# A change to a kernel

A Trainium2 kernel in Tile for eight cores. Each change is traced through the code before it is run; then its result is given, and at the end why.

## The inputs

From the reference program:

~~~python
kernel_name = 'mk_prb_d1_jaxref_r4_da2450'
~~~

The reference program's inputs, by name, type and shape, before any split over the cores:

~~~text
L0_attn_x: bfloat16 [32, 512, 256]
L0_attn_Wq: bfloat16 [256, 256]
L0_attn_bq: bfloat16 [256]
L0_attn_Wk: bfloat16 [256, 256]
L0_attn_bk: bfloat16 [256]
L0_attn_Wv: bfloat16 [256, 256]
L0_attn_bv: bfloat16 [256]
L0_attn_Wp: bfloat16 [256, 256]
L0_attn_bp: bfloat16 [256]
L0_attn_Wo: bfloat16 [256, 256]
L0_attn_bo: bfloat16 [256]
L0_attn_u: bfloat16 [1, 16, 1, 16]
L0_attn_v: bfloat16 [1, 16, 1, 16]
L0_ffn_gate_w: bfloat16 [256, 8]
L0_ffn_w1: bfloat16 [8, 256, 1024]
L0_ffn_w2: bfloat16 [8, 1024, 256]
~~~

## The kernel

This version passes the check below.

~~~python
import numpy as np
import ml_dtypes
import concourse.bass as bass
from concourse import mybir
BF = mybir.dt.bfloat16
F32 = mybir.dt.float32
U16 = mybir.dt.uint16
ACTF = mybir.ActivationFunctionType
ALU = mybir.AluOpType
AX = mybir.AxisListType
NF = 44
KHI = 33
NR = 2 * NF - 1
NP = 88
EPS = 1e-5
def input_shard_spec():
    return {"L0_attn_x": (("core_a", "core_b", "hbm"), None, None)}
def _tables():
    idx = np.arange(128.0)
    w = 10000.0 ** (-2 * idx / 256)
    fr = np.concatenate([np.linspace(0, w[KHI], NF - KHI), w[:KHI]])
    mm = np.arange(512.0)
    E = np.concatenate([np.sin(mm[:, None] * w), np.cos(mm[:, None] * w)], 1)
    m = mm - 255.5
    B = np.concatenate([np.cos(m[:, None] * fr), np.sin(m[:, None] * fr[1:])], 1)
    M = np.linalg.lstsq(B, E, rcond=1e-13)[0]
    def tab(a):
        a = a[:, None] * fr
        return np.concatenate([np.cos(a), np.sin(a[:, 1:])], 1).T
    j = np.arange(512.0)
    EL = np.zeros((96, 512))
    EU = np.zeros((96, 512))
    EL[:NR] = tab(j - 0.5)
    EU[:NR] = tab(j - 512.5)
    EL[NP] = 1.0
    EU[NP + 1] = 1.0
    b = (j[None, :] - 256.0) * fr[:, None]
    CS = np.zeros((96, 2, 512))
    CS[:NF, 0] = np.cos(b)
    CS[NF:NR, 0] = np.cos(b[1:])
    CS[:NF, 1] = -np.sin(b)
    CS[NF:NR, 1] = np.sin(b[1:])
    MX = np.zeros((256, 194))
    MX[:, :NR] = M.T
    MX[:, 96 + 1:96 + NF] = M[NF:].T
    MX[:, 96 + NF:96 + NR] = M[1:NF].T
    em1 = np.concatenate([np.cos(-256.5 * fr), np.sin(-256.5 * fr[1:])])
    MX[:, 192] = M.T @ em1
    BPI = np.zeros((1, 194))
    BPI[0, 0] = 1.0
    BPI[0, 192] = 1.0
    return EL, EU, CS, MX, BPI
def _bf(a):
    return np.ascontiguousarray(a).astype(ml_dtypes.bfloat16)
def kernel(tc, ins, outs):
    nc = tc.nc
    PS = bass.MemoryType.PSUM
    DR = bass.MemoryType.DRAM
    out = outs[0]
    xin_d = ins["L0_attn_x"]
    EL, EU, CS, MX, BPI = _tables()
    p = np.arange(128)
    ident = np.eye(128)
    iota = np.tile(np.arange(128.0)[None], (128, 1))
    mxh = _bf(MX).astype(np.float64)
    mxl = MX - mxh
    mxp = np.zeros((128, 2, 2, 194))
    for d in range(2):
        mxp[:, d, 0] = mxh[128 * d:128 * d + 128]
        mxp[:, d, 1] = mxl[128 * d:128 * d + 128]
    hm = np.zeros((128, 2, 16))
    for hf in range(2):
        for r in range(128):
            hm[r, hf, hf * 8 + r // 16] = 1.0
    bpi = np.zeros((128, 194))
    bpi[0] = BPI[0]
    c16_np = np.concatenate([ident, iota + 1.0, hm.reshape(128, -1)], 1)
    mxc_np = np.concatenate([mxp.reshape(128, -1), bpi], 1)
    O_ID, O_IO, O_HM = 0, 128, 256
    O_BP = 4 * 194
    c32_np = np.concatenate(
        [ident, ((p // 16) % 2 == 0)[:, None], ((p // 16) % 2 == 1)[:, None], p[:, None] + 1, (p != 127)[:, None]], 1
    ).astype(np.float32)
    etab_np = np.zeros((128, 4, 512))
    etab_np[0:96] = np.concatenate([EL[:, None], EU[:, None], CS], 1)
    mask_np = np.ascontiguousarray((p[:, None] > p[None, :126] + 1).astype(np.uint16))
    c16_d = nc.inline_tensor(_bf(c16_np), name="c16")
    mxc_d = nc.inline_tensor(_bf(mxc_np), name="mxc")
    c32_d = nc.inline_tensor(np.ascontiguousarray(c32_np), name="c32")
    zr_d = nc.inline_tensor(_bf(np.zeros((32, 4 * 514))), name="zrows")
    et_d = nc.inline_tensor(_bf(etab_np), name="etab")
    mk_d = nc.inline_tensor(mask_np, name="umask")
    vec, act, pool, pe, sp = nc.vector, nc.scalar, nc.gpsimd, nc.tensor, nc.sync
    with (
        tc.tile_pool(name="keep", bufs=1) as keep,
        tc.tile_pool(name="dram", bufs=1, space=DR) as dram,
    ):
        c32 = keep.tile([128, 132], F32, name="c32t")
        act.dma_start(out=c32[:], in_=c32_d[:])
        c16 = keep.tile([128, c16_np.shape[1]], BF, name="c16t")
        act.dma_start(out=c16[:], in_=c16_d[:])
        idb = c16[:, O_ID:O_ID + 128]
        iot = c16[:, O_IO:O_IO + 128]
        id32 = c32[:, 0:128]
        def wload(name, n, eng):
            t = keep.tile([128, 2, n], BF, name=name.lower() + "_w")
            eng.dma_start(out=t[:], in_=ins["L0_" + name].rearrange("(c p) n -> p c n", p=128))
            return t
        gw = wload("ffn_gate_w", 8, act)
        cols_b = keep.tile([128, 5, 2], BF, name="cols_b")
        for i, nm in enumerate(["attn_bq", "attn_bk", "attn_bv"]):
            pool.dma_start(out=cols_b[:, i, :], in_=ins["L0_" + nm].rearrange("(c p) -> p c", p=128))
        for i, nm in enumerate(["attn_u", "attn_v"]):
            pool.dma_start(out=cols_b[:, 3 + i, :],
                           in_=ins["L0_" + nm].rearrange("a h b q -> (a h b q)").rearrange("(c p) -> p c", p=128))
        NG = 16
        KL = [keep.tile([128, 4, 512], BF, name=f"KL{i}") for i in range(2)]
        KU = [keep.tile([128, 4, 512], BF, name=f"KU{i}") for i in range(2)]
        GP = [keep.tile([128, 2, 4, 514], BF, name=f"GP{i}") for i in range(2)]
        GX = [GP[i // 2][:, i % 2] for i in range(4)]
        GX += [keep.tile([128, 4, 514], BF, name=f"GX{i}")[:] for i in range(4, NG)]
        xn = keep.tile([128, 16, 256], BF, name="xn")
        qvT = keep.tile([128, 2, 2048], BF, name="qvT")
        V = keep.tile([128, 16, 16, 17], BF, name="V")
        EV = keep.tile([128, 16, 16, 17], BF, name="EV")
        E = keep.tile([128, 16, 16], BF, name="E")
        h2 = keep.tile([128, 4, 8, 256], BF, name="h2")
        pT = keep.tile([128, 4, 4, 8], F32, name="pT")
        pTb = keep.tile([128, 4, 4, 8], BF, name="pTb")
        posT = keep.tile([128, 4, 32], F32, name="posT")
        sdc = keep.tile([128, 16, 16], F32, name="sdc")
        ATz = keep.tile([128, 2, 2, 192], BF, name="ATz")
        bo_r = keep.tile([1, 256], BF, name="bo_r")
        ones = keep.tile([128, 128], BF, name="ones")
        vec.memset(ones[:], 1.0)
        qu_d = dram.tile([256, 2048], BF, name="qu_d")
        k_d = dram.tile([256, 2048], BF, name="k_d")
        pos_d = dram.tile([32, 512], BF, name="pos_d")
        y_d = [dram.tile([512, 256], BF, name=f"y_d{b}") for b in range(3)]
        r_d = [dram.tile([8, 128 * 1024], BF, name=f"r_d{b}") for b in range(3)]
        with (
            tc.tile_pool(name="pro", bufs=1) as pro,
            tc.tile_pool(name="prt", bufs=3) as prt,
            tc.tile_pool(name="pps", bufs=3, space=PS) as pps,
            tc.tile_pool(name="pps1", bufs=1, space=PS) as pps1,
        ):
            x_sb = pro.tile([128, 16, 256], BF, name="x_sb")
            for b in range(4):
                sp.dma_start(out=x_sb[:, 4 * b:4 * b + 4, :],
                             in_=xin_d[b].rearrange("(t p) d -> p t d", p=128))
            wq = wload("attn_Wq", 256, sp)
            wk = wload("attn_Wk", 256, sp)
            wv = wload("attn_Wv", 256, sp)
            wp = wload("attn_Wp", 256, sp)
            wo = wload("attn_Wo", 256, sp)
            brow = keep.tile([1, 2, 256], BF, name="brow")
            sp.dma_start(out=brow[:, 0, :], in_=ins["L0_attn_bp"].rearrange("(a n) -> a n", a=1))
            sp.dma_start(out=brow[:, 1, :], in_=ins["L0_attn_bo"].rearrange("(a n) -> a n", a=1))
            umask = keep.tile([128, 126], U16, name="umask_t")
            sp.dma_start(out=umask[:], in_=mk_d[:])
            cst = keep.tile([96, 2, 512], BF, name="cst")
            sp.dma_start(out=cst[:], in_=et_d[0:96, 2:4, :])
            warm = pro.tile([128, 1], F32, name="warm")
            act.activation(warm[:], ones[:, 0:1], ACTF.Exp)
            mxc = pro.tile([128, mxc_np.shape[1]], BF, name="mxc_t")
            sp.dma_start(out=mxc[:], in_=mxc_d[:])
            mhalf = pro.tile([128, 16], F32, name="mhalf")
            pool.memset(mhalf[:], -0.5)
            mv = pro.tile([128, 16, 2], F32, name="mv")
            rstd = pro.tile([128, 16], F32, name="rstd")
            xT = pro.tile([128, 2, 2048], BF, name="xT")
            xnT = pro.tile([128, 2, 2048], BF, name="xnT")
            man = tc.manual_schedule(engines={mybir.EngineType.DVE, mybir.EngineType.Pool})
            man.__enter__()
            cols = pro.tile([128, 5, 2], F32, name="cols")
            pool.tensor_copy(cols[:], cols_b[:])
            bqu = pro.tile([128, 2], F32, name="bqu")
            bqv = pro.tile([128, 2], F32, name="bqv")
            pool.tensor_tensor(bqu[:], cols[:, 0, :], cols[:, 3, :], op=ALU.add)
            pool.tensor_tensor(bqv[:], cols[:, 0, :], cols[:, 4, :], op=ALU.add)
            def flip(src, dst, b):
                for d in range(2):
                    tp = pps.tile([128, 512], BF, name="tp", tag="tp", bufs=2)
                    for t in range(4):
                        pe.transpose(tp[:, t * 128:(t + 1) * 128],
                                     src[:, 4 * b + t, d * 128:(d + 1) * 128], idb)
                    act.copy(dst[:, d, b * 512:(b + 1) * 512], tp[:])
            gs = pps1.tile([128, 8], F32, name="gs", tag="m2")
            for d in range(2):
                pe.matmul(gs[:], ones[:], gw[:, d, :], start=(d == 0), stop=(d == 1))
            gss = pro.tile([128, 8], F32, name="gss")
            act.copy(gss[:], gs[:])
            zp = pps1.tile([128, 16, 8], F32, name="zp", tag="m1")
            for b in range(4):
                for t in range(4 * b, 4 * b + 4):
                    st = prt.tile([128, 6], F32, name="st")
                    vec.bn_stats(st[:], x_sb[:, t, :])
                    vec.bn_aggr(mv[:, t, :], st[:])
                bs = slice(4 * b, 4 * b + 4)
                vec.tensor_scalar(rstd[:, bs], mv[:, bs, 1], EPS, None, op0=ALU.add)
                pool.tensor_tensor(rstd[:, bs], rstd[:, bs], mhalf[:, bs], op=ALU.pow)
                flip(x_sb, xT, b)
                for t in range(4 * b, 4 * b + 4):
                    for d in range(2):
                        pe.matmul(zp[:, t, :], xT[:, d, t * 128:(t + 1) * 128], gw[:, d, :],
                                  start=(d == 0), stop=(d == 1))
            mean = mv[:, :, 0]
            z = pro.tile([128, 16, 8], F32, name="z")
            B168 = [128, 16, 8]
            vec.tensor_tensor(z[:], mean.unsqueeze(2).broadcast_to(B168),
                              gss[:].unsqueeze(1).broadcast_to(B168), op=ALU.mult)
            vec.tensor_tensor(z[:], zp[:], z[:], op=ALU.subtract)
            vec.tensor_tensor(z[:], z[:], rstd[:].unsqueeze(2).broadcast_to(B168), op=ALU.mult)
            zm = pro.tile([128, 16], F32, name="zm")
            vec.tensor_reduce(zm[:], z[:], axis=AX.X, op=ALU.max)
            vec.tensor_tensor(z[:], z[:], zm[:].unsqueeze(2).broadcast_to(B168), op=ALU.subtract)
            act.activation(z[:], z[:], ACTF.Exp)
            zs = pro.tile([128, 16], F32, name="zs")
            vec.tensor_reduce(zs[:], z[:], axis=AX.X, op=ALU.add)
            zr = pro.tile([128, 16], F32, name="zr")
            vec.reciprocal(zr[:], zs[:])
            vec.tensor_tensor(pT[:].rearrange("p t b e -> p b t e"), z[:].rearrange("p (b t) e -> p b t e", b=4),
                              zr[:].rearrange("p (b t) -> p b t", b=4).unsqueeze(3).broadcast_to([128, 4, 4, 8]),
                              op=ALU.mult)
            pool.tensor_copy(pTb[:], pT[:])
            pool.memset(V[:, :, :, 16:17], 1.0)
            for i in range(NG):
                pool.memset(GX[i][96:128, :, 0:1], 0.0)
                sp.dma_start(out=GX[i][64:96].rearrange("p h t -> p (h t)"), in_=zr_d[:])
            ptp = pps1.tile([32, 512], F32, name="ptp", tag="m3")
            for t in range(4):
                pe.transpose(ptp[:, t * 128:(t + 1) * 128], pT[:, t].rearrange("p b e -> p (b e)"), id32)
            pr = pro.tile([32, 512], F32, name="pr")
            act.copy(pr[:], ptp[:])
            one_r = pro.tile([32, 512], F32, name="one_r")
            pool.memset(one_r[:], 1.0)
            quT = pro.tile([128, 2, 2048], BF, name="quT")
            kT = pro.tile([128, 2, 2048], BF, name="kT")
            def project(c):
                cs = slice(c * 512, (c + 1) * 512)
                flip(xn, xnT, c)
                for hf in range(2):
                    hs = slice(hf * 128, (hf + 1) * 128)
                    pq = pps.tile([128, 512], F32, name="pq", tag="pq")
                    for d in range(2):
                        pe.matmul(pq[:], wq[:, d, hs], xnT[:, d, cs], start=(d == 0), stop=(d == 1))
                    act.activation(quT[:, hf, cs], pq[:], ACTF.Identity, bias=bqu[:, hf:hf + 1])
                    act.activation(qvT[:, hf, cs], pq[:], ACTF.Identity, bias=bqv[:, hf:hf + 1])
                    pk = pps.tile([128, 512], F32, name="pk", tag="pq")
                    for d in range(2):
                        pe.matmul(pk[:], wk[:, d, hs], xnT[:, d, cs], start=(d == 0), stop=(d == 1))
                    act.activation(kT[:, hf, cs], pk[:], ACTF.Identity, bias=cols[:, 1, hf:hf + 1])
                    sp.dma_start(out=qu_d[hs, cs], in_=quT[:, hf, cs])
                    sp.dma_start(out=k_d[hs, cs], in_=kT[:, hf, cs])
                for t in range(4 * c, 4 * c + 4, 2):
                    pv = pps.tile([128, 2, 256], F32, name="pv", tag="pq")
                    for k in range(2):
                        for d in range(2):
                            pe.matmul(pv[:, k, :], xnT[:, d, (t + k) * 128:(t + k + 1) * 128], wv[:, d, :],
                                      start=(d == 0), stop=(d == 1))
                    act.copy(V[:, t:t + 2, :, 0:16], pv[:].rearrange("p k (h q) -> p k h q", q=16))
            def pos_proj():
                at_f = pro.tile([128, 2, 193], F32, name="at_f")
                for hf in range(2):
                    pa = pps1.tile([128, 194], F32, name="pa", tag="m2")
                    n = 0
                    for d in range(2):
                        for lo in range(2):
                            o = (d * 2 + lo) * 194
                            pe.matmul(pa[:], wp[:, d, hf * 128:(hf + 1) * 128], mxc[:, o:o + 194],
                                      start=(n == 0), stop=False)
                            n += 1
                    pe.matmul(pa[:], brow[0:1, 0, hf * 128:(hf + 1) * 128], mxc[0:1, O_BP:O_BP + 194],
                              start=False, stop=True)
                    act.copy(at_f[:, hf, :], pa[:, 0:193])
                    for par in range(2):
                        pool.tensor_scalar(ATz[:, hf, par, :], at_f[:, hf, 0:192], c32[:, 128 + par:129 + par], None,
                                           op0=ALU.mult)
                pb = pps1.tile([1, 256], F32, name="pb", tag="m2")
                for d in range(2):
                    pe.matmul(pb[:], cols_b[:, 2, d:d + 1], wo[:, d, :], start=(d == 0), stop=False)
                pe.matmul(pb[:], ones[0:1, 0:1], brow[0:1, 1, :], start=False, stop=True)
                act.copy(bo_r[:], pb[:])
            wk_a = pro.tile([32, 512], F32, name="wk_a")
            m8 = None
            for r in range(16):
                src = ptp if r == 0 else wk_a
                m8 = prt.tile([32, 8], F32, name="m8")
                vec.max(m8[:], src[:])
                vec.tensor_scalar(xn[:, r, :], x_sb[:, r, :], mv[:, r, 0:1], rstd[:, r:r + 1],
                                  op0=ALU.subtract, op1=ALU.mult)
                if r < 15:
                    vec.match_replace(wk_a[:], m8[:], src[:], -1.0)
                if r % 4 == 3:
                    project(r // 4)
                    if r == 3:
                        pos_proj()
            thr = m8[:, 7:8]
            gt = pro.tile([32, 512], F32, name="gt")
            cnt = pro.tile([32, 1], F32, name="cnt")
            vec.tensor_scalar(gt[:], pr[:], thr, 0.0, op0=ALU.is_gt, op1=ALU.add, accum_out=cnt[:])
            eq = pro.tile([32, 512], F32, name="eq")
            vec.tensor_scalar(eq[:], pr[:], thr, None, op0=ALU.is_equal)
            need = pro.tile([32, 1], F32, name="need")
            vec.tensor_scalar(need[:], cnt[:], -1.0, 128.0, op0=ALU.mult, op1=ALU.add)
            ce = pro.tile([32, 512], F32, name="ce")
            vec.tensor_tensor_scan(ce[:], one_r[:], eq[:], 0.0, op0=ALU.mult, op1=ALU.add)
            vec.scalar_tensor_tensor(ce[:], ce[:], need[:], eq[:], op0=ALU.is_le, op1=ALU.mult)
            vec.tensor_tensor(gt[:], gt[:], ce[:], op=ALU.add)
            vec.tensor_tensor_scan(ce[:], one_r[:], gt[:], 0.0, op0=ALU.mult, op1=ALU.add)
            posb = pro.tile([32, 512], BF, name="posb")
            vec.tensor_tensor(posb[:], ce[:], gt[:], op=ALU.mult)
            sp.dma_start(out=pos_d[:], in_=posb[:])
            ptt = pps1.tile([128, 4, 32], BF, name="ptt", tag="m3")
            for t in range(4):
                pe.transpose(ptt[:, t, :], posb[:, t * 128:(t + 1) * 128], idb[0:32, 0:32])
            vec.tensor_copy(posT[:], ptt[:])
            man.__exit__(None, None, None)
            sp.dma_start(out=EV[0:127], in_=V[1:128])
            sp.dma_start(out=EV[127:128, 0:15], in_=V[0:1, 1:16])
            sp.dma_start(out=EV[127:128, 15:16], in_=V[0:1, 15:16])
            prd = xT
            pool.memset(prd[:, :, 2047:2048], 0.0)
            for hf in range(2):
                pool.tensor_tensor(prd[:, hf, 0:2047], quT[:, hf, 0:2047], kT[:, hf, 1:2048], op=ALU.mult)
            psn = pps1.tile([128, 16, 16], F32, name="psn", tag="m1")
            for t in range(16):
                for hf in range(2):
                    pe.matmul(psn[:, t, :], prd[:, hf, t * 128:(t + 1) * 128],
                              c16[:, O_HM + 16 * hf:O_HM + 16 * hf + 16],
                              start=(hf == 0), stop=(hf == 1))
            vec.tensor_scalar(sdc[:], psn[:], 240.0, None, op0=ALU.min)
            act.activation(E[:], sdc[:], ACTF.Exp, scale=0.25)
            E4 = E[:].rearrange("p (b t) h -> p b t h", t=4)[:, :, 3, :]
            pool.tensor_scalar(E4, E4, c32[:, 131:132], None, op0=ALU.mult)
        with (
            tc.tile_pool(name="at", bufs=2) as at,
            tc.tile_pool(name="psG", bufs=2, space=PS) as psG,
        ):
            steps = [(b, hg, hh) for b in range(4) for hg in range(4) for hh in range(4)]
            N = len(steps)
            state = {}
            def load_q(g):
                b, hg = divmod(g, 4)
                gx = GX[g % NG]
                qsrc = qu_d[hg * 64:hg * 64 + 64, b * 512:(b + 1) * 512].rearrange("(h q) t -> q h t", q=16)
                sp.dma_start(out=gx[96:112, :, 0:512], in_=qsrc)
                sp.dma_start(out=gx[112:128, :, 1:513], in_=qsrc)
            def load_k(g):
                b, hg = divmod(g, 4)
                ksrc = k_d[hg * 64:hg * 64 + 64, b * 512:(b + 1) * 512].rearrange("(h q) t -> q h t", q=16)
                sp.dma_start(out=KL[g % 2][96:112, :, :], in_=ksrc)
                sp.dma_start(out=KU[g % 2][112:128, :, :], in_=ksrc)
            def unit_mm(u):
                g, j = divmod(u, 4)
                b, hg = divmod(g, 4)
                if j == 0:
                    load_q(g)
                pr_, wch = divmod(j, 2)
                if wch == 0:
                    state["tt"] = [at.tile([NP, 2, 512], BF, name=f"tt{i}", tag=f"tt{i}") for i in range(2)]
                gas = []
                for i in range(2):
                    h = hg * 4 + pr_ + 2 * i
                    hf, r0, par = h // 8, 32 * ((h % 8) // 2), h % 2
                    ga = psG.tile([96, 512], F32, name="ga", tag="ga")
                    pe.matmul(ga[:], ATz[r0:r0 + 32, hf, par, wch * 96:wch * 96 + 96],
                              qvT[r0:r0 + 32, hf, b * 512:(b + 1) * 512], start=True, stop=True)
                    gas.append(ga)
                state["ga"] = gas
            def unit_mul(u, i):
                wch = u % 2
                vec.tensor_tensor(state["tt"][i][:, wch, :], state["ga"][i][0:NP, :], cst[0:NP, wch, :], op=ALU.mult)
            def unit_adds(u):
                g, j = divmod(u, 4)
                pr_ = j // 2
                def one(i, tt):
                    pool.tensor_tensor(GX[g % NG][0:NP, pr_ + 2 * i, 0:512], tt[:, 0, :], tt[:, 1, :], op=ALU.add)
                return [lambda i=i, tt=state["tt"][i]: one(i, tt) for i in range(2)]
            def unit(u):
                unit_mm(u)
                unit_mul(u, 0)
                unit_mul(u, 1)
                if u % 2 == 1:
                    for f in unit_adds(u):
                        f()
            adds, stores = [], []
            PRE = 56
            NU = 64
            with (
                tc.tile_pool(name="fw", bufs=2) as fw,
                tc.tile_pool(name="fs", bufs=1) as fs,
                tc.tile_pool(name="fps", bufs=1, space=PS) as fps,
                tc.tile_pool(name="fph", bufs=3, space=PS) as fph,
                tc.tile_pool(name="fpo", bufs=2, space=PS) as fpo,
                            ):
                for i in range(2):
                    for h in range(4):
                        sp.dma_start(out=KL[i][:, h, :], in_=et_d[:, 0, :])
                        sp.dma_start(out=KU[i][:, h, :], in_=et_d[:, 1, :])
                def weights(e):
                    w1 = fw.tile([128, 2, 1024], BF, name="w1")
                    sp.dma_start(out=w1[:], in_=ins["L0_ffn_w1"][e].rearrange("(c p) n -> p c n", p=128))
                    w2 = fw.tile([128, 8, 256], BF, name="w2")
                    sp.dma_start(out=w2[:], in_=ins["L0_ffn_w2"][e].rearrange("(c p) n -> p c n", p=128))
                    return w1, w2
                def sel_part(e, sel, b):
                    for t in range(4):
                        vec.tensor_scalar(sel[:, b, t, :], iot, posT[:, t, 8 * b + e:8 * b + e + 1], None,
                                          op0=ALU.is_equal)
                def gather(sel, xi, d):
                    px = fps.tile([128, 512], F32, name="px")
                    for b in range(4):
                        for t in range(4):
                            pe.matmul(px[:, b * 128:(b + 1) * 128], xn[:, 4 * b + t, d * 128:(d + 1) * 128],
                                      sel[:, b, t, :], start=(t == 0), stop=(t == 3))
                    act.copy(xi[:, d, :], px[:])
                def gates(e, sel):
                    pg = fpo.tile([128, 4], F32, name="pg", tag="po")
                    for b in range(4):
                        for t in range(4):
                            pe.matmul(pg[:, b:b + 1], sel[:, b, t, :], pTb[:, t, b, e:e + 1],
                                      start=(t == 0), stop=(t == 3))
                    g = fs.tile([128, 4], F32, name="g", bufs=2)
                    vec.tensor_copy(g[:], pg[:])
                    return g
                def experts():
                    todo_u = list(range(PRE))
                    def go():
                        if todo_u:
                            unit(todo_u.pop(0))
                    w = weights(0)
                    sel = fs.tile([128, 4, 4, 128], BF, name="sel")
                    for b in range(4):
                        sel_part(0, sel, b)
                    xi = fs.tile([128, 2, 512], BF, name="xi")
                    gather(sel, xi, 0)
                    gather(sel, xi, 1)
                    g = gates(0, sel)
                    for e in range(8):
                        w1, w2 = w
                        more = e < 7
                        if more:
                            w = weights(e + 1)
                            sel = fs.tile([128, 4, 4, 128], BF, name="sel")
                            xi2 = fs.tile([128, 2, 512], BF, name="xi")
                        for t in (2 * e, 2 * e + 1):
                            pool.tensor_tensor(EV[:, t], EV[:, t],
                                               E[:, t, :].unsqueeze(2).broadcast_to([128, 16, 17]), op=ALU.mult)
                        hid = fs.tile([128, 8, 512], BF, name="hid")
                        for f in range(8):
                            ph = fph.tile([128, 512], F32, name="ph")
                            for d in range(2):
                                pe.matmul(ph[:], w1[:, d, f * 128:(f + 1) * 128], xi[:, d, :],
                                          start=(d == 0), stop=(d == 1))
                            act.activation(hid[:, f, :], ph[:], ACTF.Gelu_apprx_tanh)
                            if f in (2, 5):
                                go()
                            if f % 2 == 0 and more:
                                sel_part(e + 1, sel, f // 2)
                        go()
                        if more:
                            gather(sel, xi2, 0)
                        for b in range(0, 4, 2):
                            po = fpo.tile([128, 2, 256], F32, name="po", tag="po")
                            for k in range(2):
                                go()
                                for f in range(8):
                                    pe.matmul(po[:, k, :], hid[:, f, (b + k) * 128:(b + k + 1) * 128], w2[:, f, :],
                                              start=(f == 0), stop=(f == 7))
                            for k in range(2):
                                act.activation(h2[:, b + k, e, :], po[:, k, :], ACTF.Copy, scale=g[:, b + k:b + k + 1])
                            if b == 0 and more:
                                gather(sel, xi2, 1)
                                g2 = gates(e + 1, sel)
                        if more:
                            xi, g = xi2, g2
                ET = mybir.EngineType
                with tc.manual_schedule(engines={ET.PE, ET.DVE, ET.Activation, ET.Pool}):
                    experts()
            with (
                tc.tile_pool(name="rc", bufs=1) as rc,
                tc.tile_pool(name="psS", bufs=4, space=PS) as psS,
                tc.tile_pool(name="psU", bufs=1, space=PS) as psU,
                tc.tile_pool(name="psA", bufs=1, space=PS) as psA,
            ):
                every = [GP[k][:].rearrange("p a h c -> p (a h c)")[:, 0:4096]
                         .rearrange("p (r t d) -> p r t d", r=8, t=2) for k in range(2)]
                PT = [rc.tile([128, 8 + 2048], BF, name=f"PT{i}") for i in range(3)]
                for i in range(3):
                    vec.memset(PT[i][:, 0:8], 0.0)
                xr = rc.tile([128, 16, 256], BF, name="xr")
                for b in range(4):
                    sp.dma_start(out=xr[:, 4 * b:4 * b + 4, :],
                                 in_=xin_d[b].rearrange("(t p) d -> p t d", p=128))
                def stage_u(n):
                    b, hg, hh = steps[n]
                    if hh == 0 and n + 4 < N:
                        load_k(n // 4 + 1)
                    ku, gx = KU[(n // 4) % 2], GX[(n // 4) % NG]
                    U = psU.tile([128, 4, 126], F32, name="U", tag="U")
                    for t in range(4):
                        c = 128 * t
                        pe.matmul(U[:, t, :], ku[:, hh, c:c + 128], gx[:, hh, c + 1:c + 127], start=True, stop=True)
                    state["U", n] = U
                def stage_s(n):
                    b, hg, hh = steps[n]
                    kl, ku, gx = KL[(n // 4) % 2], KU[(n // 4) % 2], GX[(n // 4) % NG]
                    stage_u(n)
                    U = state.pop(("U", n))
                    pt = PT[n % 3]
                    u = PRE + n
                    for t in range(4):
                        c = 128 * t
                        S = psS.tile([128, 512], F32, name="S", tag="S")
                        if t > 0:
                            pe.matmul(S[:, 0:c], ku[:, hh, c:c + 128], gx[:, hh, 1:c + 1], start=True, stop=False,
                                      skip_group_check=True)
                        pe.matmul(S[:, c:512], kl[:, hh, c:c + 128], gx[:, hh, c:512], start=(t == 0), stop=True,
                                  skip_group_check=True)
                        vec.copy_predicated(S[:, c:c + 126], umask[:], U[:, t, :])
                        act.activation(pt[:, 8 + 512 * t:8 + 512 * t + 512], S[:], ACTF.Exp, scale=0.25)
                    if u < NU:
                        unit_mm(u)
                        unit_mul(u, 0)
                        unit_mul(u, 1)
                    if adds:
                        adds.pop(0)()
                    if u < NU and u % 2 == 1:
                        adds.extend(unit_adds(u))
                    pa = pt[:, 7:7 + 129]
                    dg = bass.AP(pa.tensor, pa.offset, [list(pa.ap[0]), [640, 4], [1, 129]])
                    pool.affine_select(dg, dg, [[0, 4], [1, 129]], ALU.not_equal, 0.0, base=0, channel_multiplier=-1)
                def stage_o(n):
                    b, hg, hh = steps[n]
                    h = hg * 4 + hh
                    pt = PT[n % 3]
                    if hh == 0:
                        av = state["av"] = psA.tile([128, 4, 4, 17], F32, name="av", tag="av")
                        for s in range(4):
                            pe.matmul(av[:, s], idb, EV[:, 4 * b + s, 4 * hg:4 * hg + 4, :],
                                      start=(s == 0), stop=False, skip_group_check=True)
                    av = state["av"]
                    for t in range(4):
                        for s in range(4):
                            o = 8 + 512 * t + 128 * s
                            pe.matmul(av[:, s, hh, :], pt[:, o:o + 128], V[:, 4 * b + t, h, :],
                                      start=False, stop=(t == 3), skip_group_check=True)
                    if hh == 3:
                        if hg == 0:
                            state["ctx", b] = rc.tile([128, 4, 256], BF, name="ctx", bufs=2)
                        ctx = state["ctx", b]
                        rec = at.tile([128, 4, 4], F32, name="rec")
                        vec.reciprocal(rec[:], av[:, :, :, 16])
                        vec.tensor_tensor(
                            ctx[:, :, hg * 64:hg * 64 + 64].rearrange("p s (h q) -> p s h q", q=16),
                            av[:, :, :, 0:16], rec[:].unsqueeze(3).broadcast_to([128, 4, 4, 16]), op=ALU.mult)
                def prep_sel(b):
                    pbc = rc.tile([128, 8, 512], BF, name="pbc", bufs=1)
                    sp.dma_start(out=pbc[:], in_=pos_d[8 * b:8 * b + 8, :].rearrange("(a e) t -> a e t", a=1)
                                 .broadcast_to([128, 8, 512]))
                    state["pbc"] = pbc
                def part_sel(k):
                    if k == 0:
                        state["selT"] = rc.tile([128, 8, 512], BF, name="selT", bufs=1)
                    vec.tensor_scalar(state["selT"][:, 2 * k:2 * k + 2, :], state["pbc"][:, 2 * k:2 * k + 2, :],
                                      c32[:, 130:131], None, op0=ALU.is_equal)
                def out_t(b, hf):
                    if hf == 0:
                        state["cT"] = rc.tile([128, 2, 512], BF, name="cT", bufs=1)
                    ctx, cT = state["ctx", b], state["cT"]
                    tp = psG.tile([128, 512], BF, name="tpc", tag="ga")
                    for s in range(4):
                        pe.transpose(tp[:, s * 128:(s + 1) * 128], ctx[:, s, hf * 128:(hf + 1) * 128], idb)
                    act.copy(cT[:, hf, :], tp[:])
                def out_s(b, s):
                    if s == 0:
                        state["y"] = rc.tile([128, 4, 256], BF, name="y", bufs=1)
                    po = psG.tile([128, 256], F32, name="po2", tag="ga")
                    cT = state["cT"]
                    for hf in range(2):
                        pe.matmul(po[:], cT[:, hf, s * 128:(s + 1) * 128], wo[:, hf, :], start=(hf == 0),
                                  stop=(hf == 1))
                    vec.tensor_tensor(state["y"][:, s, :], po[:], state["y0", b][:, s, :], op=ALU.add)
                def pre_a(b, s):
                    if s == 0:
                        state["y0", b] = rc.tile([128, 4, 256], F32, name="y0", bufs=2)
                    po = state["po"] = psG.tile([128, 256], F32, name="po2", tag="ga")
                    pe.matmul(po[:], ones[0:1, :], bo_r[:], start=True, stop=False)
                    for e in range(4):
                        pe.matmul(po[:], state["selT"][:, e, s * 128:(s + 1) * 128], h2[:, b, e, :], start=False,
                                  stop=False)
                def pre_b(b, s):
                    po = state["po"]
                    for e in range(4, 8):
                        pe.matmul(po[:], state["selT"][:, e, s * 128:(s + 1) * 128], h2[:, b, e, :], start=False,
                                  stop=(e == 7))
                    vec.tensor_tensor(state["y0", b][:, s, :], po[:], xr[:, 4 * b + s, :], op=ALU.add)
                def send(b):
                    y = state["y"]
                    if b < 3:
                        sp.dma_start(out=y_d[b][:].rearrange("(t p) d -> p t d", p=128), in_=y[:])
                        with tc.collective(replica_groups=[list(range(8))], shared_outs=[r_d[b][:]], sems=1) as cc:
                            (recv,) = cc.sems
                            inc = cc.remote_dma_broadcast_einops(
                                r_d[b][:].flatten(), y_d[b][:].flatten(), remote_sem=recv, repeat="R c -> S (R c)")
                            cc.wait_inc(recv, inc, acquire=[r_d[b][:]])
                        stores.extend(
                            lambda r=r: sp.dma_start(out=out[4 * r + b].flatten().rearrange("(p c) -> p c", p=16),
                                                     in_=r_d[b][r].rearrange("(p c) -> p c", p=16))
                            for r in range(8))
                        return
                    with tc.collective(replica_groups=[list(range(8))], shared_outs=[every[0], every[1]],
                                       sems=2) as cc:
                        for k in range(2):
                            cc.remote_dma_broadcast_einops(
                                every[k].rearrange("p r t d -> p r (t d)"),
                                y[:, 2 * k:2 * k + 2, :].rearrange("p t d -> p (t d)"),
                                remote_sem=cc.sems[k], repeat="R p f -> S p R f")
                        for k in range(2):
                            cc.wait_inc(cc.sems[k], 16, acquire=[every[k]])
                    ov = out.rearrange("(r b) (k t p) d -> b k p r t d", b=4, k=2, p=128)
                    for k in range(2):
                        for r in range(8):
                            (sp if r % 2 else act).dma_start(out=ov[b][k][:, r], in_=every[k][:, r])
                ET = mybir.EngineType
                with tc.manual_schedule(engines={ET.PE, ET.DVE, ET.Activation, ET.Pool, ET.SP}):
                    load_k(0)
                    prep_sel(0)
                    for n in range(N):
                        stage_s(n)
                        if n > 1:
                            stage_o(n - 2)
                        b, k = divmod(n, 16)
                        for _ in range(2 if b == 3 else 1):
                            if stores and (k >= 11 or k < 4):
                                stores.pop(0)()
                        if 4 <= k < 8:
                            part_sel(k - 4)
                        if b > 0 and k == 2:
                            out_t(b - 1, 1)
                        if b > 0 and k in (3, 4):
                            out_s(b - 1, 2 * k - 6)
                            out_s(b - 1, 2 * k - 5)
                        if b > 0 and k == 5:
                            send(b - 1)
                        if 8 <= k:
                            (pre_b if k % 2 else pre_a)(b, (k - 8) // 2)
                        if k == 15:
                            out_t(b, 0)
                            if b < 3:
                                prep_sel(b + 1)
                    stage_o(N - 2)
                    stage_o(N - 1)
                    out_t(3, 1)
                    for s in range(4):
                        out_s(3, s)
                    send(3)
                    while stores:
                        stores.pop(0)()
~~~

## The check

Each version is built for the chip and then run in the instruction-level simulator with its race detector on. The run must end, and the outputs must be finite and agree with the reference within bounds. A version can fail by a data race, a semaphore race, a deadlock, NaN or inf, wrong values, a read of memory that it has not written, or a refusal by the build. The simulator fills memory that was never written with NaN and refuses most reads of bytes that still belong to an earlier tile. Tile gives a tile its slot at its first write; tiles of one tag take their slots in the order in which the code first writes them, while other ready work may be reordered; a deadlock over slots is found when the kernel is built.

## Change 1, to the kernel above

~~~diff
--- before.py
+++ after.py
@@ -223,9 +223,8 @@
                               zr[:].rearrange("p (b t) -> p b t", b=4).unsqueeze(3).broadcast_to([128, 4, 4, 8]),
                               op=ALU.mult)
             pool.tensor_copy(pTb[:], pT[:])
-            pool.memset(V[:, :, :, 16:17], 1.0)
             for i in range(NG):
-                pool.memset(GX[i][96:128, :, 0:1], 0.0)
+                vec.memset(GX[i][96:128, :, 0:1], 0.0)
                 sp.dma_start(out=GX[i][64:96].rearrange("p h t -> p (h t)"), in_=zr_d[:])
             ptp = pps1.tile([32, 512], F32, name="ptp", tag="m3")
             for t in range(4):
@@ -281,20 +280,34 @@
                     pe.matmul(pb[:], cols_b[:, 2, d:d + 1], wo[:, d, :], start=(d == 0), stop=False)
                 pe.matmul(pb[:], ones[0:1, 0:1], brow[0:1, 1, :], start=False, stop=True)
                 act.copy(bo_r[:], pb[:])
+            for c in range(4):
+                for t in range(4 * c, 4 * c + 4):
+                    pool.tensor_scalar(xn[:, t, :], x_sb[:, t, :], mv[:, t, 0:1], rstd[:, t:t + 1],
+                                       op0=ALU.subtract, op1=ALU.mult)
+                project(c)
+            pos_proj()
+            pool.memset(V[:, :, :, 16:17], 1.0)
             wk_a = pro.tile([32, 512], F32, name="wk_a")
             m8 = None
             for r in range(16):
                 src = ptp if r == 0 else wk_a
                 m8 = prt.tile([32, 8], F32, name="m8")
                 vec.max(m8[:], src[:])
-                vec.tensor_scalar(xn[:, r, :], x_sb[:, r, :], mv[:, r, 0:1], rstd[:, r:r + 1],
-                                  op0=ALU.subtract, op1=ALU.mult)
                 if r < 15:
                     vec.match_replace(wk_a[:], m8[:], src[:], -1.0)
-                if r % 4 == 3:
-                    project(r // 4)
-                    if r == 3:
-                        pos_proj()
+            prd = xT
+            pool.memset(prd[:, :, 2047:2048], 0.0)
+            psn = pps1.tile([128, 16, 16], F32, name="psn", tag="m1")
+            for c in range(4):
+                lo, hi = max(512 * c - 1, 0), 512 * c + 511
+                for hf in range(2):
+                    pool.tensor_tensor(prd[:, hf, lo:hi], quT[:, hf, lo:hi], kT[:, hf, lo + 1:hi + 1], op=ALU.mult)
+            for t in range(16):
+                for hf in range(2):
+                    pe.matmul(psn[:, t, :], prd[:, hf, t * 128:(t + 1) * 128],
+                              c16[:, O_HM + 16 * hf:O_HM + 16 * hf + 16],
+                              start=(hf == 0), stop=(hf == 1))
+            act.copy(sdc[:], psn[:])
             thr = m8[:, 7:8]
             gt = pro.tile([32, 512], F32, name="gt")
             cnt = pro.tile([32, 1], F32, name="cnt")
@@ -319,20 +332,6 @@
             sp.dma_start(out=EV[0:127], in_=V[1:128])
             sp.dma_start(out=EV[127:128, 0:15], in_=V[0:1, 1:16])
             sp.dma_start(out=EV[127:128, 15:16], in_=V[0:1, 15:16])
-            prd = xT
-            pool.memset(prd[:, :, 2047:2048], 0.0)
-            for hf in range(2):
-                pool.tensor_tensor(prd[:, hf, 0:2047], quT[:, hf, 0:2047], kT[:, hf, 1:2048], op=ALU.mult)
-            psn = pps1.tile([128, 16, 16], F32, name="psn", tag="m1")
-            for t in range(16):
-                for hf in range(2):
-                    pe.matmul(psn[:, t, :], prd[:, hf, t * 128:(t + 1) * 128],
-                              c16[:, O_HM + 16 * hf:O_HM + 16 * hf + 16],
-                              start=(hf == 0), stop=(hf == 1))
-            vec.tensor_scalar(sdc[:], psn[:], 240.0, None, op0=ALU.min)
-            act.activation(E[:], sdc[:], ACTF.Exp, scale=0.25)
-            E4 = E[:].rearrange("p (b t) h -> p b t h", t=4)[:, :, 3, :]
-            pool.tensor_scalar(E4, E4, c32[:, 131:132], None, op0=ALU.mult)
         with (
             tc.tile_pool(name="at", bufs=2) as at,
             tc.tile_pool(name="psG", bufs=2, space=PS) as psG,
@@ -444,9 +443,6 @@
                             w = weights(e + 1)
                             sel = fs.tile([128, 4, 4, 128], BF, name="sel")
                             xi2 = fs.tile([128, 2, 512], BF, name="xi")
-                        for t in (2 * e, 2 * e + 1):
-                            pool.tensor_tensor(EV[:, t], EV[:, t],
-                                               E[:, t, :].unsqueeze(2).broadcast_to([128, 16, 17]), op=ALU.mult)
                         hid = fs.tile([128, 8, 512], BF, name="hid")
                         for f in range(8):
                             ph = fph.tile([128, 512], F32, name="ph")
@@ -454,25 +450,27 @@
                                 pe.matmul(ph[:], w1[:, d, f * 128:(f + 1) * 128], xi[:, d, :],
                                           start=(d == 0), stop=(d == 1))
                             act.activation(hid[:, f, :], ph[:], ACTF.Gelu_apprx_tanh)
-                            if f in (2, 5):
+                            if f < 2 and more:
+                                sel_part(e + 1, sel, 2 * f)
+                                sel_part(e + 1, sel, 2 * f + 1)
+                            if f in (4, 7):
                                 go()
-                            if f % 2 == 0 and more:
-                                sel_part(e + 1, sel, f // 2)
-                        go()
                         if more:
                             gather(sel, xi2, 0)
                         for b in range(0, 4, 2):
                             po = fpo.tile([128, 2, 256], F32, name="po", tag="po")
                             for k in range(2):
-                                go()
                                 for f in range(8):
                                     pe.matmul(po[:, k, :], hid[:, f, (b + k) * 128:(b + k + 1) * 128], w2[:, f, :],
                                               start=(f == 0), stop=(f == 7))
+                                go()
                             for k in range(2):
                                 act.activation(h2[:, b + k, e, :], po[:, k, :], ACTF.Copy, scale=g[:, b + k:b + k + 1])
-                            if b == 0 and more:
-                                gather(sel, xi2, 1)
-                                g2 = gates(e + 1, sel)
+                            if b == 0:
+                                if more:
+                                    gather(sel, xi2, 1)
+                                    g2 = gates(e + 1, sel)
+                                go()
                         if more:
                             xi, g = xi2, g2
                 ET = mybir.EngineType
@@ -627,6 +625,15 @@
                 with tc.manual_schedule(engines={ET.PE, ET.DVE, ET.Activation, ET.Pool, ET.SP}):
                     load_k(0)
                     prep_sel(0)
+                    vec.tensor_scalar(sdc[:], sdc[:], 240.0, None, op0=ALU.min)
+                    act.activation(E[:], sdc[:], ACTF.Exp, scale=0.25)
+                    E4 = E[:].rearrange("p (b t) h -> p b t h", t=4)[:, :, 3, :]
+                    vec.tensor_scalar(E4, E4, c32[:, 131:132], None, op0=ALU.mult)
+                    def ev_part(t, eng):
+                        eng.tensor_tensor(EV[:, t], EV[:, t], E[:, t, :].unsqueeze(2).broadcast_to([128, 16, 17]),
+                                          op=ALU.mult)
+                    for t in range(4):
+                        ev_part(t, vec)
                     for n in range(N):
                         stage_s(n)
                         if n > 1:
@@ -635,6 +642,8 @@
                         for _ in range(2 if b == 3 else 1):
                             if stores and (k >= 11 or k < 4):
                                 stores.pop(0)()
+                        if 8 <= k < 12 and b < 3:
+                            ev_part(4 * b + k - 4, pool)
                         if 4 <= k < 8:
                             part_sel(k - 4)
                         if b > 0 and k == 2:
~~~

### Trace

**1. Hunks in order.**
- (a) The `V[..., 16:17]` memset leaves its place. The `GX` column-0 memsets move from Pool to `vec`.
- (b) `xn` is normalised on Pool in a new loop that calls `project(c)`, then come `pos_proj()` and the `V` memset. The top-k loop loses these. `prd` is computed in four chunks, then `psn` (tag `m1`) and `act.copy(sdc[:], psn[:])`.
- (c) The old `prd`/`psn`/`E` block goes.
- (d) In the experts, the Pool `EV` products go, and `sel_part` and `go()` move.
- (e) The last phase gains the `sdc` min, `E`, `E4` and `ev_part` calls, for `t` 0..3 on `vec` and 4..15 on Pool.

**2. Memsets.** `vec.memset(GX[i][96:128, :, 0:1], 0.0)` starts at partition 96, spans 32 partitions and writes SBUF, which VectorE may write. Readers of column 0 are `gx[:, hh, c:512]` at `c`=0. Rows 96..111 are overwritten by `load_q`, rows 112..127 keep the zero. `load_q` comes later in code and overlaps the memset, so Tile orders it. The `V` ones column is now written after the four projects; its readers are the `EV` DMAs and `stage_o`, both later in code. `project` fills only `0:16`. All 17 columns are written before the first read.

**3. `xn` on Pool.** Is `pool.tensor_scalar(xn[:, t, :], x_sb..., mv[:, t, 0:1], rstd[:, t:t + 1], ...)` legal? All operands are SBUF, the two pointer scalars are both F32, and Pool already ran `tensor_scalar` with an F32 pointer for `ATz`. `c`=0 writes `t` 0..3, `c`=1 4..7, `c`=3 12..15; `flip(xn, xnT, c)` reads exactly `4*c + t`. `mv` comes from DVE and `rstd` from Pool `pow`, all earlier in code. GPSIMD cores do not wait on each other between instructions, by the Trainium skill's GPSIMD page, but each partition of `rstd` and `xn` stays within one core, and Tile adds the semaphores anyway.

**4. Pool order.** DVE and Pool are manual until `man.__exit__`. Pool runs: `pTb`, `one_r`, sixteen `xn`, four `ATz`, `V` memset, `prd`. Can one of these wait on something behind it? `ATz` waits on `at_f`, from ACT, from `pa` on PE, from `wp`, `mxc` and `brow`: no Pool input. The `V` memset may at most wait for `act.copy(V...)`, which needs PE and `xn`, already ahead. `prd` needs `quT` and `kT`, also from the projects. `pTb` waits on DVE's `pT`, which needs `zp` and `rstd`; the four `pow` instructions are earlier on Pool. No loop.

**5. DVE order.** `z`, `pT`, sixteen `GX` memsets, then `max`/`match_replace`. `vec.max` at `r`=0 reads `ptp`, transposed from `pT`, earlier on DVE. `m8` has 3 slots: at `r`=3 it takes the slot of `r`=0, whose last reader `match_replace` at `r`=0 is past. `r`=15 leaves `m8` for `thr`. DVE waits on no `project` result in this loop.

**6. PSUM tags.** `m1`: `zp` then `psn`. `zp`'s last reader is `vec.tensor_tensor(z[:], zp[:], z[:], ...)`, before `pT`; `psn` is written later. `m2`: `gs`, `pa`, `pa`, `pb`, each drained by ACT without needing its successor. `m3`: `ptp` is read by DVE at `r`=0 and by `act.copy(pr[:], ptp[:])`; `ptt` follows `posb`. The bank sum is 2+3+1+1+1 = 8, unchanged. Each `psn` column group is two matmuls with `start` on the first. A later group's `start` clears bits but not data, which is harmless once a group is complete. PE is automatic here and the printed lines do not show its ordering within the bank beyond Tile's tracking of the tile.

**7. `prd` chunks.** `lo, hi`: `c`=0 gives 0..511, `c`=1 gives 511..1023, `c`=3 gives 1535..2047 (end exclusive). The union is 0..2046 and 2047 is the memset. `kT` indexes reach 2047, the last. `prd` is `xT`, whose last readers are the `zp` matmuls; that overwrite is tracked and those matmuls do not depend on it. `act.copy(sdc[:], psn[:])` writes a `keep` tile, so the data survive the pool's close.

**8. Experts.** The count of `go()` must be 56: `f` in (4,7) gives 2, the two `k` in two `b` give 4, `b == 0` gives 1; 7×8 = 56. At `e`=7 the last one still runs, being outside `if more`. `sel_part` with `f`=0 does `b` 0,1 and `f`=1 does 2,3, so all four precede `gather(sel, xi2, 0)`.

Is one `sel` slot a trap? `sel` for `e+1` is first written at `f`=0 of `e`; the readers of the older one, `gather(...,1)` and `gates`, sit in the previous trip. `xi2` is written by ACT after the `f`=7 `ph` matmuls, the last readers of `xi`; ACT's Gelu at `f`=7 comes first in its queue.

Tag `po`: `po(b0)`, `pg`, `po(b2)`, two slots; `po(b2)` needs `po(b0)` drained by the `h2` activations, which precede it on ACT and need `g`, made a trip earlier. The next `po(b0)` needs `pg` drained by `vec.tensor_copy`. DVE reaches that copy after the multiplies of the `k`=1 unit, whose matmuls precede the gather on PE. Tag `ga` has two slots, each unit uses two and its multiplies follow before the next unit. Orders agree on PE, DVE and ACT, at `e`=0, a middle trip and 7.

**9. `E` and `EV`.** `vec.tensor_scalar(sdc...)`, `Exp`, then `E4` on `vec`, then four products. The min still precedes `Exp`, so 0.25·240 = 60 does not overflow BF16. `E4` takes `t` = 3, 7, 11, 15, before any product. `EV` is read in `stage_o(n)` with `hh`=0, at loop trip `n+2`. For `b`=0 the first read is trip 2; `EV` 0..3 are done ahead. For `b`=0, `k`=8..11 the index `4 * b + k - 4` gives 4..7; `b`=1 gives 8..11; `b`=2 gives 12..15. The first reads are trips 18, 34 and 50, after trips 11, 27 and 43. Each `t` is multiplied once. The earlier users, the `EV` DMAs, stand before in code and Tile tracks the overlap.

**10. Neighbours in the last phase.** Pool's added `ev_part` follows `affine_select` of the same trip and waits on `E` and on the `EV` DMAs; no old `EV` reader is pending for those `t`. ACT's `Exp` waits only on DVE's min, ahead of DVE's `copy_predicated`. No SBUF tile was added. New loop names `c`, `lo`, `hi` are shadowed by locals in the functions that use them.

**11. Forecast.** No fault was found. The riskiest new access is the PE read of `EV` for `b`=1, at trip 18; `if 8 <= k < 12 and b < 3:` closes it, as Pool's writes are issued by trip 11 and tracked. What remains uncertain is the build's view of the reordered manual queues. The version should pass.

Verdict before the run: it passes the check (chance of passing: 85 in 100).

### Result

The version passed the check.

## Why change 1 passed

A near version read memory that it had not written, or went out of bounds:

~~~text
concourse.bass_interp.WorkerFailure: Worker process crashed during simulation: 2 (exit code 1), 8 (exit code 1)
Worker 2 raised RuntimeError: Attempt to read data for sbuf tensor GX12_125 (id: 24) accessed memory that's partially uninitialized
(The other workers' errors are in this exception's `raised`, and on stderr.)
~~~

From that version to this one:

~~~diff
--- before.py
+++ after.py
@@ -464,6 +464,5 @@
                                     pe.matmul(po[:, k, :], hid[:, f, (b + k) * 128:(b + k + 1) * 128], w2[:, f, :],
                                               start=(f == 0), stop=(f == 7))
-                                if b == 2 or k == 0:
-                                    go()
+                                go()
                             for k in range(2):
                                 act.activation(h2[:, b + k, e, :], po[:, k, :], ACTF.Copy, scale=g[:, b + k:b + k + 1])
~~~

The easiest place to break was the count of `go()` calls. `todo_u = list(range(PRE))` holds 56 units, and `go()` pops one per call. Nothing drains the rest after `experts()`, and `stage_s` only issues `u = PRE + n`, units 56 to 63. This version makes 2 calls at `if f in (4, 7):`, 4 after the `po` matmuls and 1 under `if b == 0:`, so 7 × 8 = 56.

The near version guards the call with `if b == 2 or k == 0:`. That drops the call at `b` 0, `k` 1, leaving 6 × 8 = 48. Units 48 to 55 never run. By `g, j = divmod(u, 4)` those are `g` 12 and 13. Their `load_q(g)` and their adds into `GX[g % NG][0:NP, ...]` are missing, so GX12 and GX13 hold only the zero rows `[64:96]` and column 0 of `[96:128]`.

That fits the message "sbuf tensor GX12_125 ... partially uninitialized". The reader is likely the `U` matmul of `stage_u(48)`, the first use of that buffer; the message does not name the instruction. The deciding rule comes from the code (units issued must equal `PRE`) and the message (unwritten bytes may as a rule not be read). The unguarded `go()` keeps the count right.

On a chip. No chip run of this version is shown, and a pass in the simulator leaves that open.

The trace in hindsight. The forecast was right. Step 8 decided it: "7×8 = 56" recounts correctly and matches `PRE`. It did not follow what a shortage would leave unwritten, and step 11 named `EV` at trip 18 as the riskiest access, whereas the near version's run broke on `GX`. The `EV` trips recount correctly: first reads 2, 18, 34 and 50, Pool writes done by 11, 27 and 43. Step 6 rested on builder behaviour not printed for PE order within the `psn` bank; step 11 left open the build's view of the manual queues. The pass settles both for the build and simulator only.

To carry over. When a change moves or guards calls that pop work from a fixed list, recount the calls over all trips against the list's length, and map any item left over to the buffer that its missing writes would fill.
